# A change to a kernel

A Trainium2 kernel in raw Bass. Each change is traced through the code before it is run; then its result is given, and at the end why.

## The inputs

From the reference program:

~~~python
kernel_name = 'mk_xattn_ffn_d2_seqx_r4_1a2755'
~~~

The reference program's inputs, by name, type and shape:

~~~text
x: float32 [4, 512, 256]
ctx_1024: float32 [4, 64, 256]
mask_BxS2_bf1: bool [4, 64]
L0_xattn_Wq: float32 [256, 256]
L0_xattn_Wkv: float32 [256, 512]
L0_xattn_Wout: float32 [256, 256]
L0_ffn_rW1: float32 [128, 256]
L0_ffn_rb1: float32 [128]
L0_ffn_ln_g: float32 [128]
L0_ffn_ln_b: float32 [128]
L0_ffn_rW2: float32 [8, 128]
L0_ffn_rb2: float32 [8]
L0_ffn_qW: float32 [8, 256, 256]
L0_ffn_qb: float32 [8, 256]
L0_ffn_kW: float32 [8, 256, 256]
L0_ffn_kb: float32 [8, 256]
L0_ffn_vW: float32 [8, 256, 256]
L0_ffn_vb: float32 [8, 256]
L0_ffn_oW: float32 [8, 256, 256]
L0_ffn_ob: float32 [8, 256]
L1_xattn_Wq: float32 [256, 256]
L1_xattn_Wk: float32 [256, 256]
L1_xattn_Wv: float32 [256, 256]
L1_xattn_Wo: float32 [256, 256]
L1_xattn_pre_g: float32 [256]
L1_xattn_pre_b: float32 [256]
L1_xattn_ln_g: float32 [256]
L1_xattn_ln_b: float32 [256]
L1_ffn_k0: bool [512, 1024]
L1_ffn_k1: bool [1024, 1024]
L1_ffn_k2: bool [1024, 256]
L1_ffn_s0: float32 []
L1_ffn_s1: float32 []
L1_ffn_s2: float32 []
~~~

## The kernel

This version passes the check below. Parts that the changes do not touch are left out, as marked.

~~~python
from contextlib import ExitStack
import numpy as np
import concourse.bass as bass
# ... lines 4 to 9 stand in the diff
ACT = mybir.ActivationFunctionType
AX = mybir.AxisListType
P = 128
B, S, D = 4, 512, 256
T = B * S // P
TB = S // P
KC = D // P
S2 = 64
NCTX = B * S2
H0, H1 = 16, 8
E, HE, DH = 8, 16, 16
R1 = D // 2
FF = 1024
OC = FF // P
EPS = 1e-5
LOWEST = -3.4028234663852886e38
HC = HE // KC
G4 = 4
RING = 8
Q_PARTS, K_PARTS = (0, 0, 0, 1, 1, 2), (0, 1, 2, 0, 1, 0)
SPLIT_ROWS = len(Q_PARTS) * DH
MAX_ROWS = SPLIT_ROWS + 2
def bcast(ap, axis, n):
    ap = ap.unsqueeze(axis)
    shape = list(ap.shape)
    shape[axis] = n
    return ap.broadcast_to(shape)
def by(ap, n):
    dims = " ".join("abcdef"[:len(ap.shape) - 1])
    return ap.rearrange(f"{dims} (g n) -> {dims} g n", n=n)
class Steps:
    def __init__(self, engine, semaphore):
        self.engine, self.semaphore, self.count = engine, semaphore, 0
    def did(self, instruction):
        instruction.then_inc(self.semaphore, 1)
        self.count += 1
    def wait(self):
        self.engine.wait_ge(self.semaphore, self.count)
CONST_WIDTHS = (("ident", P), ("heads16", H0 // KC), ("heads8", H1 // KC), ("first", E), ("eps", 1), ("one", 1))
CONST = {name: slice(sum(w for _, w in CONST_WIDTHS[:i]), sum(w for _, w in CONST_WIDTHS[:i + 1]))
         for i, (name, _) in enumerate(CONST_WIDTHS)}
NCONST = sum(w for _, w in CONST_WIDTHS)
class Scope:
    def __init__(self, nc, name, stack):
        self.nc, self.name, self.stack = nc, name, stack
    def sem(self, name):
        return self.stack.enter_context(self.nc.semaphore(f"{self.name}_{name}"))
    def sems(self, names):
        return [self.sem(n) for n in names.split()]
    def sb(self, name, shape, dt=F32):
        return self.stack.enter_context(self.nc.sbuf_tensor(f"{self.name}_{name}", shape, dt))
def x_moments(nc, t, steps, b, done=None):
    for k in range(b * TB, (b + 1) * TB):
        steps.did(nc.vector.bn_stats(t.stats[:, k, :], t.x[:, k, :]))
    steps.wait()
    for k in range(b * TB, (b + 1) * TB):
        last = nc.vector.bn_aggr(t.x_mv[:, k, :], t.stats[:, k, :])
    if done:
        last.then_inc(done, 1)
def normalise(nc, t, b, out, src, mv):
    for i in range(TB):
        k = b * TB + i
        last = nc.vector.tensor_scalar(out[:, k, :], src[:, k, :], mv[:, k, 0:1], t.rstd[:, k:k + 1],
                                       ALU.subtract, ALU.mult)
    return last
def prepare_stage(nc, t, io, name, more, x_in, ahead, affine, rounds):
    with ExitStack() as stack:
        sc = Scope(nc, name, stack)
        loaded, own, c_var, c_std, c_normed, c_turned, c_taken = sc.sems(
            "loaded own c_var c_std c_normed c_turned c_taken")
        var_ready, std_ready, xn_ready, turned = sc.sems("var_ready std_ready xn_ready turned")
        xn = sc.sb("xn", [P, T, D])
# ... lines 82 to 90 left out
        def _(sp):
            for out, src in loads:
                sp.dma_start(out[:], src).then_inc(loaded, 16)
            for b, semaphore in enumerate(x_in or ()):
                sp.dma_start(t.x[:, b * TB:(b + 1) * TB, :], io["x"][:, b * TB:(b + 1) * TB, :]).then_inc(semaphore, 16)
            for out, src, semaphore in ahead:
                sp.dma_start(out[:], src).then_inc(semaphore, 16)
        @block.vector
        def _(dve):
            steps = Steps(dve, own)
            def normalised(j, src, mv):
                b = j % B
                dve.wait_ge(std_ready, j + 1)
                steps.did(nc.vector.reciprocal(t.rstd[:, b * TB:(b + 1) * TB], t.std[:, b * TB:(b + 1) * TB]))
                steps.wait()
                normalise(nc, t, b, xn, src, mv).then_inc(xn_ready, 1)
# ... lines 107 to 112 left out
            steps.did(nc.vector.tensor_scalar(t.bound[:], mask[:], 0.5, -LOWEST, ALU.subtract, ALU.mult))
# ... lines 114 to 118 left out
            for b in range(B):
# ... lines 120 to 122 left out
                else:
                    dve.wait_ge(xn_ready, b + 1)
                    for k in range(b * TB, (b + 1) * TB):
                        steps.did(nc.vector.bn_stats(t.stats[:, k, :], xn[:, k, :]))
# ... lines 127 to 130 left out
                if b == 0:
# ... lines 132 to 134 left out
                    for i in range(NCTX // P):
                        last = nc.vector.tensor_scalar(cn[:, i, :], cx[:, i, :], c_mv[:, i, 0:1], c_dev[:, 1, i:i + 1],
                                                       ALU.subtract, ALU.mult)
                    last.then_inc(c_normed, 1)
            for b in range(B):
                if rounds == 2:
                    normalised(B + b, xn, t.mv)
# ... lines 142 to 144 left out
        def _(act):
            def root(b, mv):
                nc.scalar.activation(t.std[:, b * TB:(b + 1) * TB], mv[:, b * TB:(b + 1) * TB, 1], ACT.Sqrt,
                                     bias=t.eps).then_inc(std_ready, 1)
# ... lines 149 to 153 left out
            for b in range(B):
                act.wait_ge(var_ready, b + 1)
                if rounds == 2:
                    act.wait_ge(xn_ready, b + 1)
                root(b, t.mv if rounds == 2 else t.x_mv)
            for c in range(KC):
                act.wait_ge(c_turned, c + 1)
                src = t.ps[:, c, 0:NCTX]
                nc.scalar.copy(t.ctxT[:, c, :], src)
                for a in range(2):
                    last = nc.scalar.copy(t.ctxT2[:, c, :, a, :], src.rearrange("p (b k) -> p b k", b=B))
# ... lines 165 to 169 left out
            for b in range(B):
                for c in range(KC):
                    act.wait_ge(turned, b * KC + c + 1)
                    out, bank = t.xnT[:, c, b * S:(b + 1) * S], t.ps[:, (b * KC + c + 4) % 8, :]
                    if affine is None:
                        nc.scalar.copy(out, bank)
# ... lines 176 to 179 left out
        def _(pe):
            pe.wait_ge(loaded, 16 * len(loads))
            for n, src in enumerate((cx, cn)):
                if n:
                    pe.wait_ge(c_normed, 1)
                for c in range(KC):
                    for i in range(NCTX // P):
                        last = nc.tensor.transpose(t.ps[:, n * KC + c, i * P:(i + 1) * P], src[:, i, c * P:(c + 1) * P],
                                                   t.ident)
                    last.then_inc(c_turned, 1)
            for b in range(B):
                pe.wait_ge(xn_ready, (rounds - 1) * B + b + 1)
                if b == 2:
                    pe.wait_ge(c_taken, 2 * KC)
                for c in range(KC):
                    for i in range(TB):
                        last = nc.tensor.transpose(t.ps[:, (b * KC + c + 4) % 8, i * P:(i + 1) * P],
                                                   xn[:, b * TB + i, c * P:(c + 1) * P], t.ident)
                    last.then_inc(turned, 1)
def layernorm_stage(nc, t, name, load):
    with ExitStack() as stack:
        sc = Scope(nc, name, stack)
        std_ready, xn_ready, turned, inverse = sc.sems("std_ready xn_ready turned inverse")
        xn = sc.sb("xn", [P, T, D])
# ... lines 204 to 208 left out
        def _(dve):
            dve.wait_ge(std_ready, 1)
            nc.vector.reciprocal(t.rstd[:], t.std[:]).then_inc(inverse, 1)
            dve.wait_ge(inverse, 1)
            for b in range(B):
                normalise(nc, t, b, xn, t.x, t.x_mv).then_inc(xn_ready, 1)
        @block.scalar
        def _(act):
            nc.scalar.activation(t.std[:], t.x_mv[:, :, 1], ACT.Sqrt, bias=t.eps).then_inc(std_ready, 1)
            for b in range(B):
                for c in range(KC):
                    act.wait_ge(turned, b * KC + c + 1)
                    nc.scalar.copy(t.xnT[:, c, b * S:(b + 1) * S], t.ps[:, b * KC + c, :])
        @block.tensor
        def _(pe):
            for b in range(B):
                pe.wait_ge(xn_ready, b + 1)
                for c in range(KC):
                    for i in range(TB):
                        last = nc.tensor.transpose(t.ps[:, b * KC + c, i * P:(i + 1) * P],
                                                   xn[:, b * TB + i, c * P:(c + 1) * P], t.ident)
                    last.then_inc(turned, 1)
def context_attention(nc, t, io, name, heads, W, W_in, order, scale, rotary, keys_in, limit, gelu, beside=None):
# ... lines 232 to 235 left out
    with ExitStack() as outer:
        so = Scope(nc, name, outer)
        w = {n: W[:, :, j, :] for j, n in enumerate(order)}
        qT = so.sb("qT", [P, KC, B * S])
# ... lines 240 to 243 left out
        with ExitStack() as stack:
            sc = Scope(nc, f"{name}_qkv", stack)
            v_ready, v_taken, made, taken, zeroed, k_sum, raw_ready, exchanged = sc.sems(
                "v_ready v_taken made taken zeroed k_sum raw_ready exchanged")
            if rotary:
                raw = sc.sb("raw", [P, 2, S])
                part = sc.sb("part", [P, 2, 2, S])
            jobs = [("k", None, c) for c in range(KC)] + [("q", b, c) for b in range(B) for c in range(KC)]
            def width(job):
                return NCTX if job[0] == "k" else S
            def target(job):
                kind, b, c = job
                return kT[:, c, :] if kind == "k" else qT[:, c, b * S:(b + 1) * S]
            block = stack.enter_context(nc.Block())
            @block.tensor
            def _(pe):
# ... lines 260 to 266 left out
                for j in range(len(jobs) + rotary):
                    if j < len(jobs):
# ... lines 269 to 271 left out
                        src = keys_in if kind == "k" else t.xnT
                        for kc in range(KC):
                            rhs = src[:, kc, :] if kind == "k" else src[:, kc, b * S:(b + 1) * S]
                            last = nc.tensor.matmul(t.ps[:, 2 * (j % 4), 0:width(jobs[j])],
                                                    w[kind][:, kc, c * P:(c + 1) * P], rhs, start=kc == 0, stop=kc == KC - 1)
                        last.then_inc(made, 1)
# ... lines 278 to 284 left out
            def _(dve):
# ... lines 286 to 289 left out
                for b in range(B):
                    dve.wait_ge(v_ready, b + 1)
                    for half in range(2):
                        r = slice(half * 64, half * 64 + 64)
                        last = nc.vector.tensor_copy(vd[r, b, :, half, 0:dh],
                                                     by(by(t.ps[r, b, 0:D], 2 * dh), dh)[:, :, half, :])
                    last.then_inc(v_taken, 1)
                if rotary:
                    dve.wait_ge(W_in, 32)
                    for j, job in enumerate(jobs):
# ... lines 300 to 303 left out
                        for a in range(2):
                            if a:
                                dve.wait_ge(exchanged, j + 1)
                            src, table = (raw[:, j % 2, 0:n], t.ps[:, 2 * (j % 4) + 1, 0:n])[a], t.rot[a]
                            out = part[:, j % 2, a, 0:n]
                            if job[0] == "k":
                                src, out, table = by(src, S2), by(out, S2), bcast(table[:, 0:S2], 1, B)
                            last = nc.vector.tensor_tensor(out, src, table, ALU.mult)
# ... lines 312 to 319 left out
            if rotary:
                @block.gpsimd
                def _(pool):
                    for j, job in enumerate(jobs):
                        pool.wait_ge(taken, j + 1)
                        n = width(job)
                        nc.gpsimd.tensor_tensor(target(job), part[:, j % 2, 0, 0:n], part[:, j % 2, 1, 0:n], ALU.add)\
                            .then_inc(k_sum, 1)
            @block.scalar
            def _(act):
                for j, job in enumerate(jobs):
                    act.wait_ge(made, j + 1)
# ... lines 332 to 335 left out
                    nc.scalar.copy(out, t.ps[:, 2 * (j % 4), 0:n]).then_inc(done, 1)
        TURN, LAG, DEEP = 2, 3, 4
        with ExitStack() as stack:
            sc = Scope(nc, f"{name}_attend", stack)
            scores_ready, bounded, max_ready, centred, exp_ready, p_turned, p_evacuated, o_ready, o_taken, \
                rsum_ready, stats_ready = sc.sems("scores_ready bounded max_ready centred exp_ready p_turned p_evacuated o_ready o_taken "
# ... lines 342 to 379 left out
            def _(dve):
                for i in range(T + LAG + gelu):
                    if i < T:
# ... lines 383 to 387 left out
                        if limit is None:
                            b = i // TB
                            for c in range(KC):
                                ins = nc.vector.tensor_tensor(by(out[:, c, :], S2), by(banks[:, c, :], S2),
# ... lines 392 to 396 left out
                        nc.vector.tensor_reduce(mx[:, i % DEEP, :], by(prob[:, i % DEEP, :], S2), AX.X, ALU.max)\
                            .then_inc(max_ready, 1)
                    if LAG <= i < T + LAG:
                        j = i - LAG
                        dve.wait_ge(o_ready, j + 1)
                        sums = by(t.ps[:, 6 + j % 2, 0:heads * (dh + 1)], dh + 1)
# ... lines 403 to 406 left out
                        nc.vector.tensor_tensor(by(o[:, j, :], dh), sums[:, :, 0:dh], bcast(rsum[:, j % 2, :], 2, dh),
# ... lines 408 to 418 left out
            def _(pool):
                for i in range(T):
                    pool.wait_ge(max_ready, i + 1)
                    pr = by(prob[:, i % DEEP, :], S2)
                    nc.gpsimd.tensor_tensor(pr, pr, bcast(mx[:, i % DEEP, :], 2, S2), ALU.subtract).then_inc(centred, 1)
            @block.scalar
            def _(act):
                for i in range(T + TURN):
                    if i >= TURN:
# ... lines 428 to 432 left out
                        nc.scalar.copy(probT[:, j % 2, :].rearrange("p (a n) -> p a n", a=n), t.ps[:, 4:4 + n, :])\
# ... lines 434 to 439 left out
def project_stage(nc, t, io, name, o, w_out):
    with ExitStack() as stack:
        sc = Scope(nc, name, stack)
        own, turned, evacuated, y_ready, y_added = sc.sems("own turned evacuated y_ready y_added")
# ... lines 444 to 446 left out
        def _(pe):
            for i in range(T + 1):
                if i < T:
# ... lines 450 to 453 left out
                    last.then_inc(turned, 1)
                if i:
                    j = i - 1
                    pe.wait_ge(evacuated, j + 1)
                    if j >= 2:
                        pe.wait_ge(y_added, j - 1)
# ... lines 460 to 462 left out
                    last.then_inc(y_ready, 1)
        @block.scalar
        def _(act):
            for i in range(T):
                act.wait_ge(turned, i + 1)
                if i >= 2:
                    act.wait_ge(y_ready, i - 1)
                nc.scalar.copy(oT[:, i % 2, :], t.ps[:, i % 2, 0:KC * P]).then_inc(evacuated, 1)
        @block.vector
        def _(dve):
            steps = Steps(dve, own)
            for j in range(T):
                dve.wait_ge(y_ready, j + 1)
                nc.vector.tensor_tensor(t.x[:, j, :], t.x[:, j, :], t.ps[:, 2 + j % 2, 0:D], ALU.add).then_inc(y_added, 1)
                if j % TB == TB - 1:
                    dve.wait_ge(y_added, j + 1)
                    x_moments(nc, t, steps, j // TB)
def gelu_stage(nc, t, io, name, o, w_out):
    HELD = 6
    with ExitStack() as stack:
        sc = Scope(nc, name, stack)
        cols_in, own, std_ready, inverse, normed, turned, evacuated, returned, v_added, y_ready, gelu_ready, \
            x_added = sc.sems("cols_in own std_ready inverse normed turned evacuated returned v_added y_ready gelu_ready x_added")
# ... lines 486 to 493 left out
        def _(pe):
            for i in range(T + 1):
                if i < T:
# ... lines 497 to 501 left out
                    last.then_inc(turned, 1)
                if i:
# ... lines 504 to 515 left out
                    last.then_inc(y_ready, 1)
        @block.scalar
        def _(act):
            nc.scalar.activation(t.std[:], t.mv[:, :, 1], ACT.Sqrt, bias=t.eps).then_inc(std_ready, 1)
            act.wait_ge(cols_in, 16)
            for i in range(T + 1):
                if i < T:
                    act.wait_ge(turned, i + 1)
                    if i >= 2:
                        act.wait_ge(y_ready, i - 1)
# ... lines 526 to 529 left out
                if i:
                    j = i - 1
                    act.wait_ge(y_ready, j + 1)
# ... lines 533 to 542 left out
        def _(dve):
            steps = Steps(dve, own)
            dve.wait_ge(std_ready, 1)
            nc.vector.reciprocal(t.rstd[:], t.std[:]).then_inc(inverse, 1)
            dve.wait_ge(inverse, 1)
            for b in range(B):
                normalise(nc, t, b, o, o, t.mv).then_inc(normed, 1)
# ... lines 550 to 560 left out
def round_steps(n):
    now, before, after, later = (0 <= m < PAIRS for m in (n, n - 1, n + 1, n + 2))
    at = {}
    def put(on, slot, place, *step):
        if on:
            at.setdefault((slot, place), []).append(step)
    for g in range(HE // G4):
        last = g == HE // G4 - 1
# ... lines 569 to 586 left out
    if n == -2:
        for b, slot in enumerate((1, 3, 4, 7)):
            put(True, slot, 0, "route_hidden", None, b)
        put(True, 9, 0, "route_norm", None, None)
    if n == -1:
        for b, slot in enumerate((0, 1, 2, 3)):
# ... lines 593 to 600 left out
    steps = []
# ... lines 602 to 613 left out
MISC_AT = {step: i for i, step in enumerate(MISC_LIST)}
ROUTE_LIST = [s for n in (-2, -1) for s in round_steps(n)
              if s[0] in ("route_hidden", "route_turn", "route_logits", "route_gates", "route_bias")]
ROUTE_AT = {(kind, a): i for i, (kind, _, a) in enumerate(ROUTE_LIST)}
# ... lines 618 to 641 left out
        for kind, m, arg in round_steps(self.n):
# ... lines 643 to 663 left out
class ExpertWeights:
    def __init__(self, sc, io):
        self.buffers = [sc.sb(n, [P, w]) for n, w in (("wqk", QW), ("wv", VW), ("wo", KC * D))]
        self.semaphores = sc.sems("wqk_in wv_in wo_in")
        self.sources = [io[n] for n in ("e_qk", "e_v", "e_o")]
    def load_first(self, sp):
        for buffer, src, semaphore in zip(self.buffers, self.sources, self.semaphores):
            sp.dma_start(buffer[:], src[0]).then_inc(semaphore, 16)
def expert_stage(nc, t, io, weights):
    with ExitStack() as stack:
        sc = Scope(nc, "experts", stack)
        wqk_in, wv_in, wo_in = weights.semaphores
        qk_moved, max_moved = sc.sems("qk_moved0 qk_moved1"), sc.sems("max_moved0 max_moved1")
        max_scores, maxed, scores, exped, summed, out_taken = sc.sems("max_scores maxed scores exped summed out_taken")
        misc_made, added, high_ready, rest_ready, mid_ready, low_ready, max_high, max_split, inverse, normed, \
            gate_ready, k_ones, v_ones, v_taken, turned_taken, sum_clear, own = sc.sems(
                "misc_made added high_ready rest_ready mid_ready low_ready max_high max_split inverse normed "
                "gate_ready k_ones v_ones v_taken turned_taken sum_clear own")
        wqk, wv, wo = weights.buffers
        qs = [sc.sb(f"qs{i}", [MAX_ROWS, HE, S], BF16) for i in range(2)]
        ks = [sc.sb(f"ks{i}", [MAX_ROWS, HE, S], BF16) for i in range(2)]
        parts = sc.sb("parts", [P, 4, 3, S], BF16)
        rest = sc.sb("rest", [P, 2, S])
        vs = [sc.sb(f"vs{i}", [P, TB, HE, DH + 1]) for i in range(2)]
        prob = sc.sb("prob", [P, RING, TB, S])
        out_sb = sc.sb("out_sb", [P, S])
        rinv = sc.sb("rinv", [P, TB, G4])
        on = sc.sb("on", [P, TB, D])
        onT = sc.sb("onT", [P, KC, S])
        nmx = sc.sb("nmx", [P, TB, HE])
        nm = sc.sb("nm", [HC, 2, S], BF16)
        gate = sc.sb("gate", [P, TB])
        ROUTE_HEAD = RING - 4
        assert T * R1 == TB * S and T * P == TB * S
# ... lines 698 to 704 left out
        r_w1, r_lg, r_pr, r_cand = by(r_w1, R1), by(r_lg, E), by(r_pr, E), by(r_cand, E)
        r_pick = r_pick.rearrange("p (a k e) -> p a k e", a=2, e=E)
        r_loads = ((r_w1, io["rW1"]), (r_rows, io["r_rows"]), (r_cols, io["r_cols"]), (r_ob[0:E, :], io["ob"]))
        r_loaded, r_made, r_hidden, r_var, r_std, r_normed, r_relu, r_logits, r_centred, r_exp, r_gates, r_turned, r_bias \
            = sc.sems("r_loaded r_made r_hidden r_var r_std r_normed r_relu r_logits r_centred r_exp r_gates r_turned r_bias")
# ... lines 710 to 730 left out
        def _(sp):
# ... lines 732 to 737 left out
            def move_split(r, m, c):
                r.wait(low_ready, project_count, m, 2 * c + 1)
                for a, (dst, order) in enumerate(((qs[m % 2], Q_PARTS), (ks[m % 2], K_PARTS))):
                    for g, part in enumerate(order):
                        sp.dma_start(dst[g * DH:(g + 1) * DH, c * HC:(c + 1) * HC, :], parts[:, 2 * c + a, part, :])\
# ... lines 743 to 765 left out
            for out, src in r_loads:
                sp.dma_start(out, src).then_inc(r_loaded, 16)
            Rounds(sp, nc, {"start": start, "row_max": step, "project": projected, "end": end})
        @block.tensor
        def _(pe):
# ... lines 771 to 780 left out
            def route_hidden(r, _, b):
# ... lines 782 to 784 left out
                for i in range(TB):
                    k = b * TB + i
                    for kc in range(KC):
                        last = nc.tensor.matmul(route_bank("route_hidden", b)[:, i * R1:(i + 1) * R1],
                                                t.xnT[:, kc, k * P:(k + 1) * P], r_w1[:, kc, :],
# ... lines 790 to 874 left out
            def project(r, m, a):
# ... lines 876 to 879 left out
                for kc in range(KC):
                    col = ((w * KC + c) * KC + kc) * P
                    last = nc.tensor.matmul(SH, wqk[:, col:col + P], t.xnT[:, kc, (m % B) * S:(m % B + 1) * S],
                                            start=kc == 0, stop=kc == KC - 1)
                last.then_inc(misc_made, 1)
            def project_v(r, m, half):
# ... lines 886 to 888 left out
                for i in range(2):
                    tok = (m % B) * S + (2 * half + i) * P
                    for kc in range(KC):
                        last = nc.tensor.matmul(SH[:, i * D:(i + 1) * D], t.xnT[:, kc, tok:tok + P],
# ... lines 893 to 911 left out
        def _(act):
# ... lines 913 to 917 left out
            def route_turn(r, _, b):
                act.wait_ge(r_made, ROUTE_AT["route_turn", b] + 1)
                nc.scalar.activation(r_hT[:, b * S:(b + 1) * S], route_bank("route_turn", b), ACT.Relu,
# ... lines 921 to 925 left out
            def route_gates(r, _, b):
                act.wait_ge(r_made, ROUTE_AT["route_gates", b] + 1)
                nc.scalar.copy(r_gT[:, b * S:(b + 1) * S], route_bank("route_gates", b)[0:E, :]).then_inc(r_turned, 1)
# ... lines 929 to 938 left out
            def project(r, m, a):
# ... lines 940 to 944 left out
                nc.scalar.activation(parts[:, a, 0, :], SH, ACT.Identity, bias=bias).then_inc(high_ready, 1)
            def values(r, m, a):
# ... lines 947 to 953 left out
                nc.scalar.copy(out_sb[:], OUT).then_inc(out_taken, 1)
            def turn_norm(r, m, c):
                r.wait(misc_made, misc_count, m, "turn_norm", c)
                nc.scalar.copy(onT[:, c, :], SH).then_inc(turned_taken, 1)
# ... lines 958 to 961 left out
        def _(dve):
# ... lines 963 to 967 left out
            def project(r, m, a):
# ... lines 969 to 974 left out
                nc.vector.scalar_tensor_tensor(rest[:, a % 2, :], SH, bias, parts[:, a, 0, :], ALU.add, ALU.subtract)\
                    .then_inc(rest_ready, 1)
            def project_v(r, m, half):
# ... lines 978 to 980 left out
                for i in range(2):
                    last = nc.vector.tensor_tensor(vs[m % 2][:, 2 * half + i, :, 0:DH], by(SH[:, i * D:(i + 1) * D], DH),
                                                   by(wv[:, KC * D:VW], DH), ALU.add)
                last.then_inc(v_taken, 1)
            def row_max(r, m, c):
# ... lines 986 to 988 left out
                elif m >= 1:
# ... lines 990 to 994 left out
                nc.vector.tensor_tensor(nm[:, 1, :], SH[0:HC, :], nm[:, 0, :], ALU.subtract).then_inc(max_split, 1)
            def turn_out(r, m, g):
# ... lines 997 to 1000 left out
                for q in range(TB):
                    last = nc.vector.tensor_tensor(by(on[:, q, g * G4 * DH:(g + 1) * G4 * DH], DH), heads[:, q, :, 0:DH],
# ... lines 1003 to 1023 left out
            def route_hidden(r, _, b):
                ks = range(b * TB, (b + 1) * TB)
                dve.wait_ge(r_made, ROUTE_AT["route_hidden", b] + 1)
                nc.vector.tensor_tensor(r_h[:, b * TB:(b + 1) * TB, :], by(route_bank("route_hidden", b), R1),
# ... lines 1028 to 1035 left out
            def route_norm(r, _, a):
                dve.wait_ge(r_std, B)
                step(nc.vector.reciprocal(t.rstd[:], t.std[:]))
                for k in range(T):
                    last = nc.vector.tensor_scalar(r_h[:, k, :], r_h[:, k, :], t.mv[:, k, 0:1], t.rstd[:, k:k + 1],
                                                   ALU.subtract, ALU.mult)
                    if k % TB == TB - 1:
                        last.then_inc(r_normed, 1)
            def largest(n):
                step(nc.vector.tensor_reduce(r_one, r_lg, AX.X, ALU.max))
                step(nc.vector.tensor_tensor(r_cand, r_lg, bcast(r_one, 2, E), ALU.is_equal))
                step(nc.vector.tensor_tensor(r_cand, r_cand, bcast(t.const[:, CONST["first"]], 1, T), ALU.mult))
                step(nc.vector.tensor_reduce(r_one, r_cand, AX.X, ALU.max))
                step(nc.vector.tensor_tensor(r_pick[:, n, :, :], r_cand, bcast(r_one, 2, E), ALU.is_equal))
            def route_pick(r, _, i):
                if i == 0:
                    dve.wait_ge(r_made, ROUTE_AT["route_logits", None] + 1)
                    nc.vector.tensor_tensor(r_lg, by(route_bank("route_logits", None)[:, 0:T * E], E),
                                            bcast(r_rows[:, R1:R1 + E], 1, T), ALU.add).then_inc(r_logits, 1)
                    dve.wait_ge(r_logits, 1)
                    step(nc.vector.tensor_reduce(r_one, r_lg, AX.X, ALU.max))
                    nc.vector.tensor_tensor(r_lg, r_lg, bcast(r_one, 2, E), ALU.subtract).then_inc(r_centred, 1)
                if i == 1:
                    dve.wait_ge(r_exp, 1)
                    step(nc.vector.tensor_reduce(r_one, r_pr, AX.X, ALU.add))
                    step(nc.vector.reciprocal(r_one, r_one))
                    step(nc.vector.tensor_tensor(r_pr, r_pr, bcast(r_one, 2, E), ALU.mult))
                if i == 2:
                    step(nc.vector.tensor_copy(r_lg, r_pr))
                    largest(0)
                if i == 3:
                    step(nc.vector.tensor_scalar(r_cand, r_pick[:, 0, :, :], -2.0, None, ALU.mult))
                    step(nc.vector.tensor_tensor(r_lg, r_lg, r_cand, ALU.add))
                if i == 4:
                    largest(1)
                if i == 5:
                    step(nc.vector.tensor_tensor(r_cand, r_pick[:, 0, :, :], r_pick[:, 1, :, :], ALU.add))
                    step(nc.vector.tensor_tensor(r_pr, r_pr, r_cand, ALU.mult))
                    step(nc.vector.tensor_reduce(r_one, r_pr, AX.X, ALU.add))
                    step(nc.vector.reciprocal(r_one, r_one))
                    nc.vector.tensor_tensor(t.gates[:].rearrange("p e k -> p k e"), r_pr, bcast(r_one, 2, E), ALU.mult)\
                        .then_inc(r_gates, 1)
            def route_bias(r, _, j):
                dve.wait_ge(r_made, ROUTE_AT["route_bias", j] + 1)
                xs = t.x[:, 2 * j:2 * j + 2, :]
                nc.vector.tensor_tensor(xs, xs, by(route_bank("route_bias", j), D), ALU.add).then_inc(r_bias, 1)
            steps = Steps(dve, own)
            nc.vector.memset(OUT, 0.0).then_inc(sum_clear, 1)
            for i in range(2):
                nc.vector.memset(vs[i][:, :, :, DH:DH + 1], 1.0).then_inc(v_ones, 1)
            Rounds(dve, nc, {"maxima": maxima, "project": project, "project_v": project_v, "row_max": row_max,
                             "turn_out": turn_out, "add": add, "route_hidden": route_hidden, "route_norm": route_norm,
                             "route_pick": route_pick, "route_bias": route_bias})
        @block.gpsimd
        def _(pool):
            def project(r, m, a):
                r.wait(rest_ready, project_count, m, a)
                if m >= 1:
                    r.wait(qk_moved[a // 2], moved_count, m - 1)
                nc.gpsimd.tensor_tensor(parts[:, a, 1, :], rest[:, a % 2, :], t.one.broadcast_to([P, S]), ALU.mult)\
                    .then_inc(mid_ready, 1)
                r.wait(mid_ready, project_count, m, a)
                if m >= 2 and a % 2:
                    r.wait(scores, score_count, m - 2, HC * (a // 2 + 1) - 1, TB - 1)
                nc.gpsimd.tensor_tensor(parts[:, a, 2, :], rest[:, a % 2, :], parts[:, a, 1, :], ALU.subtract)\
                    .then_inc(low_ready, 1)
                if a == 3 and m < 2 and r.expert is None:
                    pool.wait_ge(low_ready, project_count(m, a))
                    nc.gpsimd.memset(ks[m][SPLIT_ROWS:MAX_ROWS, :, :], 1.0).then_inc(k_ones, 1)
                    pool.wait_ge(k_ones, m + 1)
            Rounds(pool, nc, {"project": project})
EARLY = 2
def sign_steps():
# ... lines 1109 to 1128 stand in the diff
    steps = sign_steps()
    units = [s for s in steps if s[0] in ("layer0", "layer1")]
    unit = {s: i for i, s in enumerate(units)}
    early = [("layer1", 0, c) for c in range(EARLY)]
    turns = [s for s in units if s not in early]
    bank = {s: t.ps[:, i % 4, :] for i, s in enumerate(turns)} | {s: t.ps[:, 4 + i, :] for i, s in enumerate(early)}
# ... lines 1135 to 1153 stand in the diff
                sp.wait_ge(y_added, (b + 1) * TB)
                sp.dma_start(io["out"][:, b * TB:(b + 1) * TB, :], t.x[:, b * TB:(b + 1) * TB, :]).then_inc(stored, 16)
            sp.wait_ge(stored, 16 * B)
        @block.tensor
# ... lines 1158 to 1166 stand in the diff
                for c in range(EARLY):
# ... lines 1168 to 1174 stand in the diff
                    pe.wait_ge(kept, unit[had_before[this]] + 1)
                for k in range(OC - 1 if this in early else 0, n):
                    if kind == "layer1" and c == 0:
                        pe.wait_ge(low, unit["layer0", b, k] + 1)
                    last = add_chunk(bank[this], w, src, k, n, c)
                last.then_inc(made, 1)
            def output(b, i):
                j = b * TB + i
                if j < EARLY:
                    pe.wait_ge(kept, unit["layer1", 0, j] + 1)
                if j >= 2:
                    pe.wait_ge(y_added, j - 1)
# ... lines 1187 to 1201 stand in the diff
                                                       xn[:, b % 2, i, c * P:(c + 1) * P], t.ident)
                    last.then_inc(turned, 1)
                elif kind == "output":
                    output(b, a)
                elif kind == "early":
                    sum_early(a)
                elif kind != "normalise":
                    products(kind, b, a)
        @block.scalar
        def _(act):
            def root(b):
# ... lines 1213 to 1222 stand in the diff
                if kind == "turn":
                    x_part(b)
                if kind not in ("layer0", "layer1"):
                    continue
# ... lines 1227 to 1242 stand in the diff
            def normalise(b):
                dve.wait_ge(std_ready, b + 1)
                own_steps.did(nc.vector.reciprocal(t.rstd[:, b * TB:(b + 1) * TB], t.std[:, b * TB:(b + 1) * TB]))
                if b >= 2:
                    dve.wait_ge(turned, b - 1)
                own_steps.wait()
                for i in range(TB):
                    k = b * TB + i
                    last = nc.vector.tensor_scalar(xn[:, b % 2, i, :], t.x[:, k, :], t.x_mv[:, k, 0:1], t.rstd[:, k:k + 1],
                                                   ALU.subtract, ALU.mult)
# ... lines 1253 to 1266 stand in the diff
                    normalise(b)
                elif kind == "turn":
                    x_part(b)
                elif kind == "output":
                    j = b * TB + a
                    dve.wait_ge(y_ready, j + 1)
# ... lines 1273 to 1287 stand in the diff
    with ExitStack() as stack:
        sc = Scope(nc, "main", stack)
        t = State()
        t.ps = stack.enter_context(nc.psum_tensor("ps", [P, 8, 512], F32))
        t.const = sc.sb("const", [P, NCONST])
        t.x = sc.sb("x", [P, T, D])
        t.xnT = sc.sb("xnT", [P, KC, B * S])
        t.gates = sc.sb("gates", [P, E, T])
        t.stats = sc.sb("stats", [P, T, 6])
        t.mv = sc.sb("mv", [P, T, 2])
        t.x_mv = sc.sb("x_mv", [P, T, 2])
        t.std = sc.sb("std", [P, T])
        t.rstd = sc.sb("rstd", [P, T])
        t.ident = t.const[:, CONST["ident"]]
        t.eps = t.const[:, CONST["eps"]]
        t.one = t.const[:, CONST["one"]]
        t.heads = {16: t.const[:, CONST["heads16"]], 8: t.const[:, CONST["heads8"]]}
        def context_buffers(si):
            t.ctxT = si.sb("ctxT", [P, KC, NCTX])
            t.ctxT2 = si.sb("ctxT2", [P, KC, B, 2, S2])
            t.ctxnT = si.sb("ctxnT", [P, KC, NCTX])
            t.bound = si.sb("bound", [P, NCTX])
            t.pre = si.sb("pre", [P, 2, KC])
        with ExitStack() as inner:
            si = Scope(nc, "first", inner)
            context_buffers(si)
            rot = si.sb("rot", [P, 2 * S + P])
            t.rot, t.exchange = [rot[:, 0:S], rot[:, S:2 * S]], rot[:, 2 * S:]
            order = ("q", "k", "v", "o")
            W, W_in = si.sb("w", [P, KC, len(order), D]), si.sem("w_in")
            prepare_stage(nc, t, io, "prepare0", [(t.const, io["const"])], si.sems("x_in0 x_in1 x_in2 x_in3"),
                          [(rot, io["rot"], W_in), (W, io["a0"], W_in)], None, 1)
            context_attention(nc, t, io, "attn0", H0, W, W_in, order, (D // H0) ** -0.5, True, t.ctxT, None, False)
        with ExitStack() as inner:
# ... lines 1322 to 1330 stand in the diff
        with ExitStack() as inner:
            si = Scope(nc, "second", inner)
            context_buffers(si)
            order = ("q", "k", "v", "o")
            W, W_in, signs_in = si.sb("w", [P, KC, len(order), D]), si.sem("w_in"), si.sem("signs_in")
            words = [si.sb(f"words{i}", [P, rows, width // 4], U32)
                     for i, (rows, width) in enumerate(((2 * KC, FF), (OC, FF), (OC, D)))]
            def make_signs(dve):
                signs = [w[:].bitcast(U8) for w in words]
                dve.wait_ge(signs_in, 16 * 4)
                nc.vector.tensor_tensor(t.w0[:], signs[0][:, 0:KC, :], signs[0][:, KC:2 * KC, :], ALU.subtract)
                nc.vector.tensor_scalar(t.w1[:], signs[1], 2.0, -1.0, ALU.mult, ALU.add).then_inc(t.signs_ready, 1)
                nc.vector.tensor_scalar(t.w2[:], signs[2], 2.0, -1.0, ALU.mult, ALU.add).then_inc(t.signs_ready, 1)
                nc.vector.tensor_scalar(t.sv4[:, 0:1], t.sv[:, 0:1], 4.0, None, ALU.mult)
                nc.vector.tensor_scalar(t.sv4[:, 1:2], t.sv[:, 1:2], 2.0, None, ALU.mult).then_inc(t.signs_ready, 1)
            prepare_stage(nc, t, io, "prepare1", [], None, [(W, io["a1"], W_in)] + [
                (out, io[n], signs_in) for out, n in zip(words + [t.sv], ("k0", "k1", "k2", "sv"))],
                          (t.pre[:, 0, :], t.pre[:, 1, :]), 2)
            context_attention(nc, t, io, "attn1", H1, W, W_in, order, D ** -0.5, False, t.ctxnT, 1e4 * D ** 0.5,
                              True, make_signs)
        sign_stage(nc, t, io)
def constants():
    const = np.zeros((P, NCONST), np.float32)
    rows = np.arange(P)
    const[:, CONST["ident"]] = np.eye(P)
    dh = D // H0
    for heads in (H0, H1):
        const[:, CONST[f"heads{heads}"]] = rows[:, None] // (D // heads) == np.arange(heads // KC)[None]
    const[:, CONST["first"]] = np.arange(E, 0, -1)
    const[:, CONST["eps"]] = EPS
    const[:, CONST["one"]] = 1
    div = np.exp(np.arange(0, dh, 2, dtype=np.float32) * np.float32(-np.log(10000.0) / dh))
    angle = (np.arange(S, dtype=np.float32)[:, None] * div).T
    which = rows % dh
    sign = np.where(which < dh // 2, -1, 1).astype(np.float32)[:, None]
    exchange = np.eye(P)[(rows // dh) * dh + (rows + dh // 2) % dh]
    rot = np.concatenate([np.cos(angle)[which % (dh // 2)], np.sin(angle)[which % (dh // 2)] * sign, exchange], 1)
    return const, rot.astype(np.float32)
def lay_out(i):
    f = lambda name: np.asarray(i[name])
    chunks = lambda w: w.reshape(w.shape[0] // P, P, -1).transpose(1, 0, 2)
    rep = lambda row: np.broadcast_to(row, (P,) + row.shape)
    cols = lambda v: v.reshape(-1, P).T
    a = {}
    a["const"], a["rot"] = constants()
    a["x"] = f("x").reshape(T, P, D).transpose(1, 0, 2)
    a["ctx"] = f("ctx_1024").reshape(NCTX // P, P, D).transpose(1, 0, 2)
    a["mask"] = rep(f("mask_BxS2_bf1").view(np.uint8).reshape(NCTX))
    a["pre"] = np.stack([cols(f("L1_xattn_pre_g")), cols(f("L1_xattn_pre_b"))], 1)
    wq, wkv, wo = f("L0_xattn_Wq"), f("L0_xattn_Wkv"), f("L0_xattn_Wout")
    a["a0"] = np.stack([chunks(w) for w in (wq, wkv[:, :D], wkv[:, D:], wo)], 2)
    a["a1"] = np.stack([chunks(f(f"L1_xattn_W{n}")) for n in "qkvo"], 2)
    a["a1_cols"] = np.stack([cols(f("L1_xattn_ln_g")), cols(f("L1_xattn_ln_b"))], 1)
    a["rW1"] = chunks(f("L0_ffn_rW1").T)
    a["r_rows"] = np.concatenate([rep(f("L0_ffn_rb1")), rep(f("L0_ffn_rb2"))], 1)
    a["r_cols"] = np.concatenate([f("L0_ffn_ln_g")[:, None], f("L0_ffn_ln_b")[:, None], f("L0_ffn_rW2").T], 1)
    a["ob"] = f("L0_ffn_ob")
    order = np.arange(D).reshape(KC, HC, DH).transpose(0, 2, 1).reshape(KC, P)
    qk, biases = [], []
    for n in "qk":
        w = f(f"L0_ffn_{n}W").transpose(0, 2, 1)
        w = w.reshape(E, KC, P, D)[:, :, :, order]
        qk.append(w.transpose(0, 2, 3, 1, 4).reshape(E, P, -1))
        biases.append(f(f"L0_ffn_{n}b")[:, order].transpose(0, 2, 1))
    a["e_qk"] = np.concatenate(qk + biases, 2)
# ... lines 1396 to 1402 left out
def kernel(**inputs):
# ... lines 1404 to 1413 left out
    return np.ascontiguousarray(out.transpose(1, 0, 2)).reshape(B, S, D)
~~~

## The check

Each version is built for the chip and then run in the instruction-level simulator with its race detector on. The run must end, and the outputs must be finite and agree with the reference within bounds. A version can fail by a data race, a semaphore race, a deadlock, NaN or inf, wrong values, a read of memory that it has not written, or a refusal by the build. The simulator fills memory that was never written with NaN and refuses most reads of bytes that still belong to an earlier tile.

## Change 1, to the kernel above

~~~diff
--- before.py
+++ after.py
@@ -4,6 +4,7 @@
 from concourse import mybir
 F32 = mybir.dt.float32
 BF16 = mybir.dt.bfloat16
+F32R = mybir.dt.float32r
 U8 = mybir.dt.uint8
 U32 = mybir.dt.uint32
 ALU = mybir.AluOpType
@@ -1109,20 +1110,18 @@
     steps = [("normalise", 0, None), ("turn", 0, None), ("normalise", 1, None)]
     for c in range(OC):
         steps.append(("layer0", 0, c))
-        if c == 0:
-            steps.append(("turn", 1, None))
         if c >= 2:
             steps.append(("early", 0, c - 2))
-    steps += [("early", 0, OC - 2)] + [("layer1", 0, c) for c in range(EARLY)]
+    steps += [("turn", 1, None), ("early", 0, OC - 2)] + [("layer1", 0, c) for c in range(EARLY)]
     for b in range(B):
         for c in range(OC):
             if b or c >= EARLY:
                 steps.append(("layer1", b, c))
+            if b and c == 0:
+                steps += [("output", b - 1, i) for i in range(TB)]
             if b + 1 < B:
                 steps.append(("layer0", b + 1, c))
-            if b and c < TB:
-                steps.append(("output", b - 1, c))
-            if b + 2 < B and c in (1, OC // 2):
+            if b + 2 < B and c in (1, OC - 1):
                 steps.append(("normalise" if c == 1 else "turn", b + 2, None))
     return steps + [("output", B - 1, i) for i in range(TB)]
 def sign_stage(nc, t, io):
@@ -1135,19 +1134,18 @@
     had_before = {s: turns[i - 4] for i, s in enumerate(turns) if i >= 4}
     with ExitStack() as stack:
         sc = Scope(nc, "sign", stack)
-        x_high, x_rest, x_mid, x_low = sc.sems("x_high x_rest x_mid x_low")
-        std_ready, own, xn_ready, turned = sc.sems("std_ready own xn_ready turned")
-        made, kept, high, left, mid, low, y_ready, y_added, stored = sc.sems(
-            "made kept high left mid low y_ready y_added stored")
-        xn = sc.sb("xn", [P, 2, TB, D])
-        xp = sc.sb("xp", [P, 2, 3, KC, S], BF16)
-        xr = sc.sb("xr", [P, KC, S])
-        hp = [[sc.sb(f"hp{layer}_{i}", [P, 3, OC, S], BF16) for i in range(2)] for layer in range(2)]
-        hf = sc.sb("hf", [P, 2, S])
-        hr = sc.sb("hr", [P, 2, S])
+        x_high, x_low, std_ready, own, xn_ready, turned = sc.sems("x_high x_low std_ready own xn_ready turned")
+        made, kept, high, low, y_ready, y_added, stored = sc.sems("made kept high low y_ready y_added stored")
+        xp = sc.sb("xp", [P, 2, KC, S], F32R)
+        hp = [[sc.sb(f"hp{layer}_{i}", [P, 2, OC, S], F32R) for i in range(n)] for layer, n in enumerate((2, 1))]
+        free = t.xnT[:].rearrange("p c n -> p (c n)")
+        xn = free[:, 0:2 * TB * D].rearrange("p (a i n) -> p a i n", a=2, n=D)
+        hf = by(free[:, 2 * TB * D:2 * TB * D + 2 * S], S)
         block = stack.enter_context(nc.Block())
         def layer_of(kind):
             return 0 if kind == "layer0" else 1
+        def parts_of(kind, b):
+            return hp[0][b % 2] if kind == "layer0" else hp[1][0]
         @block.sync
         def _(sp):
             for b in range(B):
@@ -1158,9 +1156,9 @@
         def _(pe):
             pe.wait_ge(t.signs_ready, 3)
             def add_chunk(target, w, src, k, n, c):
-                for part in range(3):
+                for part in range(2):
                     last = nc.tensor.matmul(target, w[:, k, c * P:(c + 1) * P], src[:, part, k, :],
-                                            start=k == 0 and part == 0, stop=k == n - 1 and part == 2)
+                                            start=k == 0 and part == 0, stop=k == n - 1 and part == 1)
                 return last
             def sum_early(k):
                 pe.wait_ge(low, unit["layer0", 0, k] + 1)
@@ -1168,7 +1166,7 @@
                     add_chunk(bank["layer1", 0, c], t.w1, hp[0][0], k, OC, c)
             def products(kind, b, c):
                 this = kind, b, c
-                w, src, n = (t.w0, xp[:, b % 2, :, :, :], KC) if kind == "layer0" else (t.w1, hp[0][b % 2], OC)
+                w, src, n = (t.w0, xp, KC) if kind == "layer0" else (t.w1, hp[0][b % 2], OC)
                 if kind == "layer0":
                     pe.wait_ge(x_low, b + 1)
                 if this in had_before:
@@ -1187,15 +1185,15 @@
                 for k in range(OC):
                     if i == 0:
                         pe.wait_ge(low, unit["layer1", b, k] + 1)
-                    for part in range(3):
-                        last = nc.tensor.matmul(t.ps[:, 4 + j % 2, 0:D], hp[1][b % 2][:, part, k, i * P:(i + 1) * P],
-                                                t.w2[:, k, :], start=k == 0 and part == 0, stop=k == OC - 1 and part == 2)
+                    for part in range(2):
+                        last = nc.tensor.matmul(t.ps[:, 4 + j % 2, 0:D], hp[1][0][:, part, k, i * P:(i + 1) * P],
+                                                t.w2[:, k, :], start=k == 0 and part == 0, stop=k == OC - 1 and part == 1)
                 last.then_inc(y_ready, 1)
             for kind, b, a in steps:
                 if kind == "turn":
                     pe.wait_ge(xn_ready, b + 1)
                     if b:
-                        pe.wait_ge(x_rest, b)
+                        pe.wait_ge(x_low, b)
                     for c in range(KC):
                         for i in range(TB):
                             last = nc.tensor.transpose(t.ps[:, 6 + c, i * P:(i + 1) * P],
@@ -1213,10 +1211,10 @@
                 nc.scalar.activation(t.std[:, b * TB:(b + 1) * TB], t.x_mv[:, b * TB:(b + 1) * TB, 1], ACT.Sqrt,
                                      bias=t.eps).then_inc(std_ready, 1)
             def x_part(b):
-                if b >= 2:
-                    act.wait_ge(made, unit["layer0", b - 2, OC - 1] + 1)
+                if b:
+                    act.wait_ge(made, unit["layer0", b - 1, OC - 1] + 1)
                 act.wait_ge(turned, b + 1)
-                nc.scalar.copy(xp[:, b % 2, 0, :, :], t.ps[:, 6:6 + KC, :]).then_inc(x_high, 1)
+                nc.scalar.copy(xp[:, 0, :, :], t.ps[:, 6:6 + KC, :]).then_inc(x_high, 1)
             for b in range(B):
                 root(b)
             for kind, b, c in steps:
@@ -1227,16 +1225,16 @@
                 u, layer = unit[kind, b, c], layer_of(kind)
                 act.wait_ge(made, u + 1)
                 if u >= 2:
-                    act.wait_ge(left, u - 1)
+                    act.wait_ge(low, u - 1)
                 nc.scalar.activation(hf[:, u % 2, :], bank[kind, b, c], ACT.Relu, scale=t.sv4[:, layer:layer + 1])\
                     .then_inc(kept, 1)
                 act.wait_ge(kept, u + 1)
-                if c == 0 and b >= 2:
-                    if layer == 0:
+                if c == 0:
+                    if layer == 0 and b >= 2:
                         act.wait_ge(made, unit["layer1", b - 2, OC - 1] + 1)
-                    else:
-                        act.wait_ge(y_ready, (b - 1) * TB)
-                nc.scalar.copy(hp[layer][b % 2][:, 0, c, :], hf[:, u % 2, :]).then_inc(high, 1)
+                    if layer == 1 and b >= 1:
+                        act.wait_ge(y_ready, b * TB)
+                nc.scalar.copy(parts_of(kind, b)[:, 0, c, :], hf[:, u % 2, :]).then_inc(high, 1)
         @block.vector
         def _(dve):
             own_steps = Steps(dve, own)
@@ -1253,14 +1251,7 @@
                 last.then_inc(xn_ready, 1)
             def x_part(b):
                 dve.wait_ge(x_high, b + 1)
-                if b:
-                    dve.wait_ge(x_low, b)
-                nc.vector.tensor_tensor(xr[:], t.ps[:, 6:6 + KC, :], xp[:, b % 2, 0, :, :], ALU.subtract)\
-                    .then_inc(x_rest, 1)
-                dve.wait_ge(x_rest, b + 1)
-                nc.vector.tensor_copy(xp[:, b % 2, 1, :, :], xr[:]).then_inc(x_mid, 1)
-                dve.wait_ge(x_mid, b + 1)
-                nc.vector.tensor_tensor(xp[:, b % 2, 2, :, :], xr[:], xp[:, b % 2, 1, :, :], ALU.subtract)\
+                nc.vector.tensor_tensor(xp[:, 1, :, :], t.ps[:, 6:6 + KC, :], xp[:, 0, :, :].bitcast(F32), ALU.subtract)\
                     .then_inc(x_low, 1)
             for kind, b, a in steps:
                 if kind == "normalise":
@@ -1273,15 +1264,10 @@
                     nc.vector.scalar_tensor_tensor(t.x[:, j, :], t.ps[:, 4 + j % 2, 0:D], t.sv[:, 2:3], t.x[:, j, :],
                                                    ALU.mult, ALU.add).then_inc(y_added, 1)
                 elif kind != "early":
-                    u, parts = unit[kind, b, a], hp[layer_of(kind)][b % 2]
+                    u, parts = unit[kind, b, a], parts_of(kind, b)
                     dve.wait_ge(high, u + 1)
-                    nc.vector.tensor_tensor(hr[:, u % 2, :], hf[:, u % 2, :], parts[:, 0, a, :], ALU.subtract)\
-                        .then_inc(left, 1)
-                    dve.wait_ge(left, u + 1)
-                    nc.vector.tensor_copy(parts[:, 1, a, :], hr[:, u % 2, :]).then_inc(mid, 1)
-                    dve.wait_ge(mid, u + 1)
-                    nc.vector.tensor_tensor(parts[:, 2, a, :], hr[:, u % 2, :], parts[:, 1, a, :], ALU.subtract)\
-                        .then_inc(low, 1)
+                    nc.vector.tensor_tensor(parts[:, 1, a, :], hf[:, u % 2, :], parts[:, 0, a, :].bitcast(F32),
+                                            ALU.subtract).then_inc(low, 1)
 class State:
     pass
 def build(nc, io):
@@ -1322,9 +1308,9 @@
             weights = ExpertWeights(Scope(nc, "expert_weights", inner), io)
             layernorm_stage(nc, t, "ln1", weights.load_first)
             expert_stage(nc, t, io, weights)
-        t.w0 = sc.sb("w0", [P, KC, FF], BF16)
-        t.w1 = sc.sb("w1", [P, OC, FF], BF16)
-        t.w2 = sc.sb("w2", [P, OC, D], BF16)
+        t.w0 = sc.sb("w0", [P, KC, FF], F32R)
+        t.w1 = sc.sb("w1", [P, OC, FF], F32R)
+        t.w2 = sc.sb("w2", [P, OC, D], F32R)
         t.sv = sc.sb("sv", [P, 3])
         t.sv4 = sc.sb("sv4", [P, 3])
         t.signs_ready = sc.sem("signs_ready")
~~~

### Trace

1. Hunks in diff order.
 - Adds the `F32R` dtype name.
 - `sign_steps`: `turn 1` moves behind all of `layer0` b=0. The four `output b-1` steps now follow `layer1 b 0` directly. `turn b+2` moves to c=7.
 - Buffers: `xp` becomes one F32R buffer of two parts; `hp[0]` has two buffers, `hp[1]` only one. `xn` and `hf` become views of `t.xnT`. `xr`, `hr` and semaphores `x_rest`, `x_mid`, `left`, `mid` go.
 - PE: `add_chunk` and `output` use two parts; `products` reads `xp`; `turn` waits on `x_low`.
 - ACT: `x_part` waits on `layer0 b-1`; `hf` reuse waits on `low`; `layer1` c=0 with b≥1 waits for `y_ready` at `b * TB`.
 - DVE: one subtraction each for `x_low` and `low`.
 - `t.w0`, `t.w1`, `t.w2` become F32R.

2. Do the views fit? `t.xnT` holds 2 × 2048 = 4096 floats per partition. `xn` takes 2 × 4 × 256 = 2048, and `hf` takes elements 2048 to 3071. They are disjoint and in range. In the sign stage, layer 0 reads `xp`, not `t.xnT`. `xn` is written by `normalise` before `turn` reads it, and `hf` by the Relu before the copy.

3. Space in the sign stage.
 - Old buffers: `hp` 4 × 24576 = 98304, `xn` 8192, `xp` 12288, `xr`, `hf` and `hr` 4096 each, weights 24576. Sum 155648 bytes.
 - New buffers: `hp` 3 × 32768 = 98304, `xp` 8192, weights 8192 + 32768 + 8192 = 49152. Sum 155648 bytes.
 - The totals are equal. The second attention scope carries 24576 more. Its printed items (persistent about 34.7 KB, weights 49 KB, scope buffers about 32 KB) leave wide room below 208 KiB, though some of its buffers are left out.

4. Operands. Each sign matmul now pairs F32R with F32R: `w` with `src[:, part, k, :]`, and `hp[1][0]` with `t.w2`. Producers write through F32R outputs: ACT copies, DVE subtractions and `make_signs`. The subtraction `xp[:, 1, :, :]` has one PSUM input and one SBUF input, within the one-PSUM-input rule of the Trainium skill's PSUM page. How F32R rounds, the Trainium skill does not say. The high part is read back with `.bitcast(F32)`, so the low part is the remainder of whatever was stored.

5. Single `xp`: can ACT overwrite it under PE? For b=1, `act.wait_ge(made, unit["layer0", 0, OC - 1] + 1)` is `made >= 8`, so the last reader of `xp` for b=0 has finished. In `sign_steps`, `turn 1` follows `layer0 0 7`, so that count is reachable. For b=2, `turn 2` follows `layer0 1 7` at c=7. The DVE read of `xp` part 0 for b-1 is covered too: PE's `turn` waits `x_low >= b`, and ACT then waits `turned >= b+1`. Banks 6 and 7 are guarded by the same chain.

6. `hf` reuse: unit u waits `low >= u-1`, which covers the subtraction of unit u-2, the last reader of that half. The ACT copy of unit u-2 comes before it through `high`. Closed by `act.wait_ge(low, u - 1)`.

7. Unit numbers. `layer0 0 0..7` are 0..7 and `layer1 0 0..1` are 8, 9. `layer0 1 0` and `layer0 1 1` are 10, 11. Then `layer1 0 2` is 12 and `layer0 1 2` is 13, alternating until `layer1 0 7` = 22 and `layer0 1 7` = 23. `turn 2` follows, then `layer1 1 0` = 24, then `output 0 0..3`, then `layer0 2 0` = 25.

8. Single `hp[1][0]`: for b=1, c=0, ACT does the Relu of unit 24, then meets `if layer == 1 and b >= 1: act.wait_ge(y_ready, b * TB)`, that is `y_ready >= 4`. Only then does it copy and increment `high` to 25. That protects the buffer from overwriting while outputs of b=0 read it. Can `y_ready` reach 4 by then?

9. PE side at that moment. `layer1 1 0` needs `low` for `layer0 1 k`, at most 24, and `kept` of an earlier unit; both are met by units up to 23. It increments `made` to 25. Output 0: j=0 < EARLY waits `kept` for unit 8, met, and the waits on `low` for `layer1 0 k` need at most 23, met. `y_ready` becomes 1. Output 1 gives `y_ready` = 2. Output 2 has `if j >= 2: pe.wait_ge(y_added, j - 1)`, that is `y_added >= 1`.

10. Who raises `y_added`? Only the DVE `output` branch. DVE walks the same `steps`, where `("layer1", 1, 0)` stands before `("output", 0, 0)`. For unit 24 it executes `dve.wait_ge(high, u + 1)`, that is `high >= 25`. It cannot come to `dve.wait_ge(y_ready, j + 1)` for j=0 until that passes. So `y_added` is still 0.

11. The cycle:
 - DVE waits for `high` 25, held by ACT.
 - ACT waits for `y_ready` 4, held by PE at 2.
 - PE waits for `y_added` 1, held by DVE.

 Is there another route? `high` is incremented only by the ACT copy, one per unit, and 24 were made. `y_ready` comes only from PE `output`. PE runs output 2 before anything later in its own program. No other block supplies any of the three. Timing plays no part; the cycle stands on every schedule.

12. Does the old order excuse it? Formerly the wait on `y_ready` applied only for `b >= 2`, at `(b - 1) * TB`, one batch further back, because `hp[1]` had two buffers. At b=1 there was no such wait. The change brought it forward to the outputs that stand behind the waiting step.

13. Anything earlier? Before unit 24, `normalise 2` waits `turned >= 1`, met by `turn 0`. `sum_early(k)` waits on `low` for units already ahead of it in the order, and reads `t.w1`, ready after `signs_ready` 3. `layer1 0 c` has b=0, so it takes no `y_ready` wait. Banks 4 and 5 for outputs 0 and 1 are released by `kept` of units 8 and 9. No race was found up to the stop.

14. Weighing. The F32R operands carry a small risk of refusal by the build. The three-engine cycle at `layer1 1 0` is certain from printed lines. The forecast is a hang in the sign stage, with PE at output 2, ACT before the high copy of unit 24, and DVE on `high`.

Verdict before the run: it deadlocks (chance of passing: 3 in 100).

### Result

The version deadlocked.

~~~text
DeadlockException: Deadlock detected!
simulate(): machine quiescent with 50 timeline(s) still parked — deadlock:
  core 0 I-14179: parked on SemWait { wait: SyncWait { sync_type: semaphore, id: 243, ant_name: Some("sign_y_added"), wait_mode: sem_ge_imm, wait_value: Some(4), wait_reg: None }, receive_overhead_ns: 0 }
  core 0 I-14521: parked on SemWait { wait: SyncWait { sync_type: semaphore, id: 243, ant_name: Some("sign_y_added"), wait_mode: sem_ge_imm, wait_value: Some(1), wait_reg: None }, receive_overhead_ns: 29 }
~~~

## Trying a fix

Step 11 found this cycle. The message's `sign_y_added` wait for 1 is PE's at output 2; the wait for 4 is the sync store's. A repair must list `output` b-1 before `layer1 b 0`: waiving ACT's wait would let `hp[1][0]` be overwritten.

~~~diff
--- before.py
+++ after.py
@@ -1116,8 +1116,8 @@
     for b in range(B):
         for c in range(OC):
+            if b and c == 0:
+                steps += [("output", b - 1, i) for i in range(TB)]
             if b or c >= EARLY:
                 steps.append(("layer1", b, c))
-            if b and c == 0:
-                steps += [("output", b - 1, i) for i in range(TB)]
             if b + 1 < B:
                 steps.append(("layer0", b + 1, c))
~~~

Before DVE asks for `high` 25, it now adds all four outputs, so PE reaches `y_ready` 4 and ACT may copy unit 24. The same holds for b=2 and b=3. Unit numbers, banks and space stay the same, since outputs are not units. Each wait now rests on an earlier step. The remaining risk is a value error or race behind the hang, chiefly from the F32R parts; it seems small. Chance of passing: 88 in 100.

The patched version passed the check.

The run confirms that the deadlock is gone, with no race and values within bounds; the patched version was not run on a chip. The patch cures the fault and keeps the single `hp[1][0]`, its reuse wait and the F32R parts. "must list" is too strong: DVE's order alone closes the cycle, and PE could still issue `layer1 b 0` before the outputs. The patch moves the outputs in the one list that PE, ACT and DVE share.

## Why change 1 failed

The deciding rule comes from the code: each engine runs its own steps in order, so nothing that the release of a wait needs may stand, on any engine, behind a wait that can end only after that release. Before the change, two `hp[1]` buffers and a wait only for `b >= 2`, one batch further back, protected these lines. The hang page of the Trainium skill names unsatisfiable waits as a cause of hangs, so a chip would hang too.

The trace in hindsight. The forecast was right. Steps 8 to 11 decided it, and their counts recount correctly. Step 12 names the old protection correctly.

Step 3 is false in "Its printed items (persistent about 34.7 KB, weights 49 KB, scope buffers about 32 KB)": the printed `qT`, `[P, KC, B * S]`, adds 16384 bytes in that scope. Its two sums of 155648 bytes hold, and the room it claims rested partly on left-out buffers.

The result settles the doubt about a build refusal, since the simulator ran. The patched version keeps the F32R operands and passes.

To carry over. When a double buffer becomes single, its reuse wait moves one use closer, here one batch. Walk every engine's step list and check that no step which the release needs, on any engine, stands behind a wait that can end only after that release.
